# A change to a kernel

A Trainium2 kernel in raw Bass. Each change is traced through the code before it is run; then its result is given, and at the end why.

## The inputs

The reference program's inputs, by name, type and shape:

~~~text
x: float32 [128, 128, 128]
adj: float32 [128, 128, 128]
L0_gnn_W: float32 [128, 128]
L0_gnn_b: float32 [128]
L0_ffn_Wr: float32 [128, 8]
L0_ffn_br: float32 [8]
L0_ffn_ln_g: float32 [8, 128]
L0_ffn_ln_b: float32 [8, 128]
L0_ffn_W1: float32 [8, 128, 512]
L0_ffn_b1: float32 [8, 512]
L0_ffn_W2: float32 [8, 512, 128]
L0_ffn_b2: float32 [8, 128]
~~~

## The kernel

This version passes the check below. Parts that the changes do not touch are left out, as marked.

~~~python
# ... lines 1 to 4 stand in the diff
F32, F16, BF16 = mybir.dt.float32, mybir.dt.float16, mybir.dt.bfloat16
I32, U32, U8 = mybir.dt.int32, mybir.dt.uint32, mybir.dt.uint8
ALU = mybir.AluOpType
ACT = mybir.ActivationFunctionType
AX = mybir.AxisListType
P = 128
EPS = 1e-5
TINY = 1.2e-38
WSCALE = 64.0
GPU = 4
ACT_HI = 10
XN = 4
WB = 16
RING_A, RING_B = 6, 12
AHEAD = 9
HINTS, HINTS_LEFT = 6, 12
WEIGHTS_AT = 16512
def ge(eng, sem, count, most=None):
    if isinstance(count, int) and most is not None:
        count = min(count, most)
    if not isinstance(count, int) or count > 0:
        eng.wait_ge(sem, count)
# ... lines 27 to 46 left out
class Weights:
# ... lines 48 to 51 left out
        self.at, self.order, self.left, self.loaded, self.lists = {}, order, 0, 0, lists
    def load(self):
        flat = self.table[:, :, :].rearrange("o t n -> o (t n)")
        self.eng.load(self.regs, flat[0:1, 2 * self.loaded:2 * self.loaded + 4])
        self.loaded += 2
    def values(self, u):
        if u not in self.at:
            for k, reg in enumerate(self.regs):
                self.at.setdefault(u + k // 2, []).append(self.eng.snap(
                    reg, min_val=0, max_val=7 * self.stride, guaranteed_mod_val=0, out_of_modulus=256))
        return self.at[u]
    def ahead(self):
        for u, n, place in itertools.islice(self.order, HINTS):
# ... lines 65 to 67 left out
    def of(self, u, n, place):
        self.left -= 1
        return self.bytes[:, bass.ds(self.at[u][n] + 2 * place, 2 * P)].bitcast(F16)
# ... lines 71 to 77 left out
def gnn_moe(nc, x, adj, gnn_w, gnn_b, wr, br, ln_g, ln_b, w1, b1, w2, b2, out):
    B, N, D = out.shape
    E, _, H = w1.shape
    HJ = H // P
    TOKENS = B * N
    UNITS = B // GPU
# ... lines 84 to 117 stand in the diff
        ones_tw = sb("ones_tw", [P, P], F16)
        neg_half = sb("neg_half", [P, 4 * GPU])
        iota_e = sb("iota_e", [P, B, E], BF16)
        iota_lo = sb("iota_lo", [P, P, WB], F16)
# ... lines 122 to 124 left out
        round_base = sb("round_base", [P, ROUNDS])
# ... lines 126 to 129 left out
        gnn_v_in = sb("gnn_v_in", [P, P])
        wr_in = sb("wr_in", [P, E])
        wr_sb = sb("wr_sb", [P, LW])
        centre = sb("centre", [P, P])
# ... lines 134 to 160 stand in the diff
        xn = sb("xn", [P, XN, P])
        with ExitStack() as a:
            x_in = sb("x_in", [P, RING_A, GPU, P], where=a)
            adj_in = sb("adj_in", [P, RING_A, GPU, P], where=a)
# ... lines 165 to 181 left out
        slot_i = sb("slot_i", [P, B], I32)
        part_i = sb("part_i", [P, B], I32)
        q_h = sb("q_h", [P, B], F16)
# ... lines 185 to 193 stand in the diff
        sums = by_round[:, 0:ROUNDS * (LISTS + 1)].rearrange("p (n s) -> p n s", n=ROUNDS)
        based = onehot[:, :, :].rearrange("p q c -> p (q c)")[:, 0:ROUNDS * LISTS].rearrange(
# ... lines 196 to 206 stand in the diff
            hi_step = sb("hi_step", [P, 2, ACT_HI, LISTS + 1], F16, where=early)
            hi_ge = sb("hi_ge", [P, 2, LISTS + 1, DVE_HI], F16, where=early)
        tile_row = sb("tile_row", [P, RING_B, ROW])
        xh = sb("xh", [P, 3, P], F16)
        xl = sb("xl", [P, 3, P], F16)
        hid_h = sb("hid_h", [P, 3, 2, HJ, P], F16)
# ... lines 213 to 218 stand in the diff
        adj_ld = [sem(f"adj_ld{r}") for r in range(RING_A)]
# ... lines 220 to 226 stand in the diff
        prep_ps, prep_ok = sem("prep_ps"), sem("prep_ok")
        (stats1_ok, mv1_ok, stats2_ok, mv2_ok, z_ok, y_ok, adjT_ps, adjT_ok, dinv_ok, xs_ok, xd_ok,
         agg_ps, agg_ok, gnn_ps, relu_ok, x1_ok, scale_ok, x1T_ps, x1T_ok, lg_ps, lg_ok) = (sem("a_" + n) for n in (
             "stats1", "mv1", "stats2", "mv2", "z", "y", "adjT_ps", "adjT", "dinv", "xs", "xd",
             "agg_ps", "agg", "gnn_ps", "relu", "x1", "scale", "x1T_ps", "x1T", "lg_ps", "lg"))
        link, pool_link, gap_ok, exp_ok, share_ok, wab_ok, pairs_ok, count_ps, count_ok, total_ps, tiles_ok, tiles_ps = (
            sem("r_" + n) for n in ("link", "pool_link", "gap", "exp", "share", "wab", "pairs", "count_ps", "count",
                                    "total_ps", "tiles", "tiles_ps"))
        before_ok, base_ok, slot_ps = (sem("r_" + n) for n in ("before", "base", "slot_ps"))
        hot_eq, wide_ok = sem("r_hot_eq"), sem("r_wide")
        slot_ok, hot_ok, step_ok, acc_ps, acc_used, list_ok, table_ok = (sem("r_" + n) for n in (
            "slot", "hot", "step", "acc_ps", "acc_used", "list", "table"))
        w1h_ok, w1l_ok, w2h_ok, w2l_ok = (sem("w_" + n) for n in ("w1h", "w1l", "w2h", "w2l"))
        w2s_ok, b1_ok = sem("w_w2s"), sem("w_b1")
# ... lines 241 to 246 stand in the diff
        SMALL = 8
        LEAN = 10
        W_LOAD, W_STEP = UNITS - 1, UNITS + 2
        W1_BANK, W1_FREED = (0, 1, 2, 3, 2, 3, 0, 1), (0, 0, 0, 0, 3, 4, 1, 2)
        CONSTS, SEEDS = 14, 3
# ... lines 252 to 257 left out
        def _(sp):
            def step(t):
# ... lines 260 to 265 left out
                if t.active[STORE]:
                    u, m, r = t.unit(STORE)
                    ge(sp, x1_ok, u + 1)
                    sp.dma_start(pick(rows_u, u)[:, :, 0:D], x1[:, r]).then_inc(rows_st[r], 16)
# ... lines 270 to 273 left out
            def experts_weights(n):
                half = slice(n % 2 * (E // 2), (n % 2 + 1) * (E // 2))
                rows_of = slice(half.start * HJ, half.stop * HJ)
                if n < 2:
                    sp.dma_start(w1_f[:, half, :], w1.rearrange("e p h -> p e h")[:, half, :]).then_inc(w1_ld[n], 16)
# ... lines 279 to 294 stand in the diff
            pool.memset(centre[:, :], -1.0 / D).then_inc(wr_zero, 1)
            pool.memset(ident[:, :], 0.0).then_inc(ident_ok, 1)
            pool.wait_ge(ident_ok, 1)
            pool.affine_select(out=ident[:, :], in_=ident[:, :], compare_op=ALU.not_equal, fill=1.0, base=0,
                               pattern=[[-1, P]], channel_multiplier=1).then_inc(ident_ok, 1)
            pool.wait_ge(wr_zero, 2)
            pool.affine_select(out=centre[:, :], in_=centre[:, :], compare_op=ALU.not_equal, fill=1.0 - 1.0 / D, base=0,
                               pattern=[[-1, P]], channel_multiplier=1).then_inc(wr_zero, 1)
            pool.wait_ge(ident_ok, 2)
            pool.affine_select(out=lean[:, :], in_=ident[:, :], compare_op=ALU.not_equal, fill=-1.0, base=1 - P,
                               pattern=[[0, P]], channel_multiplier=1).then_inc(lean_ok, 1)
# ... lines 306 to 310 left out
            pool.affine_select(out=b1_row[0:E, :, P - 1], in_=b1_row[0:E, :, P - 1], compare_op=ALU.not_equal, fill=1.0,
                               base=0, pattern=[[-1, E]], channel_multiplier=1).then_inc(lean_ok, 1)
# ... lines 313 to 315 left out
            pool.affine_select(out=b1_row[32:32 + E, :, P - 1], in_=b1_row[32:32 + E, :, P - 1],
                               compare_op=ALU.not_equal, fill=1.0, base=0, pattern=[[-1, E]],
                               channel_multiplier=1).then_inc(lean_ok, 1)
# ... lines 319 to 322 left out
            pool.iota(iota_e[...], pattern=[[0, B], [1, E]], base=-E, channel_multiplier=0,
                      allow_small_or_imprecise_dtypes=True).then_inc(pool_ok, 1)
            pool.wait_ge(pool_ok, 2)
            def const(ins):
                ins.then_inc(consts, 1)
            def tables(t):
                if t == SEEDS:
                    pool.memset(before[:, :], 1.0).then_inc(filled, 1)
                    pool.memset(later[:, :], 1.0).then_inc(filled, 1)
                    pool.wait_ge(filled, 2)
                    pool.affine_select(out=before[:, :], in_=before[:, :], compare_op=ALU.is_gt, fill=0.0,
                                       base=0, pattern=[[1, P]], channel_multiplier=-1).then_inc(filled, 1)
                    pool.affine_select(out=later[:, :], in_=later[:, :], compare_op=ALU.is_gt, fill=0.0,
                                       base=0, pattern=[[1, B]], channel_multiplier=-1).then_inc(filled, 1)
                    pool.memset(ones_tw[:, :], 1.0).then_inc(filled, 1)
# ... lines 338 to 345 stand in the diff
                    const(pool.affine_select(out=before[:, :], in_=before[:, :], compare_op=ALU.not_equal, fill=-FAR,
                                             base=0, pattern=[[1, P]], channel_multiplier=-1))
                    const(pool.memset(ones_h[:, :], 1.0))
                    small_ones(((pair_no, [[1, PAIRS]], 0, 0), (low_no, [[1, P]], 0, 0)))
# ... lines 350 to 356 stand in the diff
                for ap, pattern, base, per_row in some:
# ... lines 358 to 364 stand in the diff
                    last = pool.memset(a_ends[:, a:a + 1], float(end))
                const(last)
            def high_biases():
# ... lines 368 to 370 left out
                pool.tensor_scalar(b1_hl[0:E, :], b1_in[0:E, :], WSCALE, None, ALU.mult).then_inc(b1_ok, 1)
                pool.wait_ge(b1_ok, 1)
                pool.tensor_scalar(b1_hl[32:32 + E, :], b1_in[32:32 + E, :], WSCALE, None, ALU.mult).then_inc(b1_ok, 1)
                pool.wait_ge(b1_ok, 2)
                pool.tensor_scalar(b2_h[32:33], b2_in[32:33], WSCALE, None, ALU.mult).then_inc(b2_ok, 1)
# ... lines 376 to 378 left out
            def step(t):
                if t.active[STAT1] or t.active[STAT2]:
                    u, m, r = t.unit(0)
                    cols = slice(0 if t.active[STAT1] else 2 * GPU, 4 * GPU if t.active[STAT2] else 2 * GPU)
# ... lines 383 to 398 left out
            for e in range(E):
                pool.wait_ge(w2s_ok, e + 1)
                pool.tensor_tensor(wts[:, e, W2L:W2L + H], w2_f[:, e, :], wts[:, e, W2H:W2H + H],
                                   ALU.subtract).then_inc(w2l_ok, 1)
            made = [0]
            def then(ins):
                made[0] += 1
                ins.then_inc(pool_link, 1)
                pool.wait_ge(pool_link, made[0])
            s = {n: t[:, :] for n, t in sm.items()}
            pool.wait_ge(share_ok, 1)
            then(pool.tensor_tensor(s["w2"], s["e"], s["w1"], ALU.mult))
            pool.tensor_tensor(s["t1"], s["first"], s["w1"], ALU.mult)
# ... lines 412 to 445 stand in the diff
                act.dma_start(dst, src).then_inc(loaded, 16)
            small(gnn_w_in[:, :], gnn_w, gnn_ld)
            small(gnn_b_col[:, :], gnn_b.rearrange("(d a) -> d a", a=1), gnn_ld)
# ... lines 449 to 520 left out
            for k in range(first, E):
                halves(k)
                some = slice((k - first) * PAIRS // (E - first), (k - first + 1) * PAIRS // (E - first))
# ... lines 524 to 532 left out
            act.activation(counts[:, :], bank[3][:, SCOLS:SCOLS + PAIRS], ACT.Copy).then_inc(count_ok, 1)
            act.activation(iota_lo[:, :, :], low_no[:, :].unsqueeze(2).to_broadcast([P, P, WB]), ACT.Copy).then_inc(wide_ok, 1)
            act.activation(iota_ge[:, :, :], iota_hi[:, :].unsqueeze(2).to_broadcast([P, LISTS + 1, DVE_HI]),
                           ACT.Copy).then_inc(wide_ok, 1)
            act.wait_ge(slot_ok, 1)
            for n in range(ROUNDS):
                for c in range(ACT_HI):
                    ge(act, acc_ps, WB * (n - 2) + c + 1)
                    act.activation(hi_step[:, n % 2, c], iota_hi[:, :], ACT.Sign,
                                   bias=sm["step_bias"][:, WB * n + c:WB * n + c + 1]).then_inc(step_ok, 1)
            act.activation(gelu_first[:, :], neg_half[0:1, 0:1], ACT.Gelu)
# ... lines 544 to 566 stand in the diff
            pe.wait_ge(ident_ok, 2)
            pe.wait_ge(gnn_sum, 3)
            pe.transpose(bank[3][:, 0:P], gnn_v_in[:, :], ident[:, :]).then_inc(prep_ps, 1)
# ... lines 570 to 572 left out
            pe.matmul(bank[4][:, 2 * E:3 * E], centre[:, :], wr_in[:, :], start=True, stop=True).then_inc(prep_ps, 1)
            def step(t):
# ... lines 575 to 581 left out
                if t.active[GNN]:
# ... lines 583 to 586 left out
                    for c in range(GPU):
                        cols = slice(c * P, (c + 1) * P)
# ... lines 589 to 656 left out
            for n in range(8):
                if n % 4 == 0:
                    pe.wait_ge(before_ok, n // 4 + 1)
                if n == 7:
                    inside_graph(n)
                to_slots(SLOT_BANK[n], ones_tw[:, :], from_before[:, graphs(n), :], stop=True).then_inc(slot_ps, 1)
            for n in range(ROUNDS):
                pe.wait_ge(acc_used, n + 1)
                pe.wait_ge(hot_ok, n + 1)
                for c in range(WB):
                    if c < ACT_HI:
                        pe.wait_ge(step_ok, ACT_HI * n + c + 1)
                    hi = hi_step[:, n % 2, c] if c < ACT_HI else hi_ge[:, n % 2, :, c - ACT_HI]
# ... lines 670 to 698 stand in the diff
                return last
            def turn(u):
                pe.wait_ge(xn_ok, u + 1)
                ge(pe, xl_ok, u - 1)
                pe.transpose(bank[4 + u % 2][:, 0:P], xn[:, u % XN], ident[:, :]).then_inc(xT_ps, 1)
            weights.load()
            for _ in range(3):
# ... lines 706 to 736 stand in the diff
        def _(dve):
            dve.wait_ge(gnn_ld, 32)
            dve.tensor_reduce(gnn_u[:, 0:1], gnn_w_in[:, :], AX.X, ALU.add).then_inc(gnn_sum, 1)
            dve.wait_ge(gnn_sum, 1)
            dve.tensor_scalar(gnn_u[:, 1:2], gnn_b_col[:, :], gnn_u[:, 0:1], 1.0 / D, ALU.subtract,
                              ALU.mult).then_inc(gnn_sum, 1)
# ... lines 743 to 824 left out
            def then(ins):
                made[0] += 1
                ins.then_inc(link, 1)
                dve.wait_ge(link, made[0])
# ... lines 829 to 878 left out
            dve.wait_ge(consts, CONSTS)
            dve.wait_ge(wide_ok, 1)
            dve.tensor_tensor(onehot[:, :, :], iota_q[:, :, :],
                              q_h[:, :].unsqueeze(1).to_broadcast([P, PAIRS, B]), ALU.is_equal).then_inc(pairs_ok, 1)
            dve.wait_ge(exp_ok, 1)
            then(dve.tensor_scalar(s["t2"], s["e"], WSCALE, WSCALE, ALU.mult, ALU.add))
            dve.reciprocal(s["w1"], s["t2"]).then_inc(share_ok, 1)
# ... lines 886 to 906 stand in the diff
                                         banks[:, SLOT_BANK[n]:SLOT_BANK[n] + 2, 0:SCOLS].rearrange(
                                             "p n (c q) -> p n c q", q=PAIRS), AX.X, ALU.min)
            then(last)
# ... lines 910 to 917 left out
            def hot(n):
                cols = slice(WB * n, WB * (n + 1))
# ... lines 920 to 927 left out
                dve.tensor_tensor(lo_hot[:, n % 2], lo_hot[:, n % 2],
                                  number[:, :].unsqueeze(1).to_broadcast([P, P, WB]), ALU.mult).then_inc(hot_ok, 1)
            def keep_sums(n):
                dve.wait_ge(acc_ps, WB * n + WB)
                dve.tensor_copy(sums[:, n, :], bank[3 + n % 2][:, 0:LISTS + 1]).then_inc(acc_used, 1)
            dve.wait_ge(wide_ok, 4)
            hot(0)
            for n in range(1, ROUNDS):
# ... lines 936 to 952 stand in the diff
            def numbers(some):
                nexts = slice(some.start + 1, some.stop + 1)
                then(dve.tensor_tensor(found[:, :, some], sums[:, :, nexts], sums[:, :, some], ALU.subtract))
                then(dve.scalar_tensor_tensor(based[:, :, some], found[:, :, some], 0.0,
                                              round_base[:, :].unsqueeze(2).to_broadcast([P, ROUNDS, some.stop - some.start]),
                                              ALU.is_gt, ALU.mult))
                then(dve.scalar_tensor_tensor(found[:, :, some], found[:, :, some], 0.5, based[:, :, some],
                                              ALU.mult, ALU.add))
# ... lines 961 to 970 stand in the diff
                dve.wait_ge(xh_ok, u + 1)
# ... lines 972 to 987 stand in the diff
                ge(dve, xT_ps, u - XN + 1)
                dve.tensor_scalar(xn[:, u % XN, 0:D - 1], tile_row[:, r, 0:D - 1], tile_row[:, r, D + 1:D + 2],
                                  tile_row[:, r, D:D + 1], ALU.subtract, ALU.mult).then_inc(xn_ok, 1)
# ... lines 991 to 1015 stand in the diff
    import concourse.bacc as bacc
    from concourse.bass_utils import run_bass_kernel_spmd
    nc = bacc.Bacc("TRN2", target_bir_lowering=False, num_devices=1)
# ... lines 1019 to 1028 left out
~~~

## The check

Each version is built for the chip and then run in the instruction-level simulator with its race detector on. The run must end, and the outputs must be finite and agree with the reference within bounds. A version can fail by a data race, a semaphore race, a deadlock, NaN or inf, wrong values, a read of memory that it has not written, or a refusal by the build. The simulator fills memory that was never written with NaN and refuses most reads of bytes that still belong to an earlier tile.

## Change 1, to the kernel above

~~~diff
--- before.py
+++ after.py
@@ -1,4 +1,5 @@
 import itertools
+import math
 from contextlib import ExitStack
 import concourse.bass as bass
 from concourse import mybir
@@ -84,34 +85,63 @@
     UW = GPU * P
     PAIRS = E * (E - 1) // 2
     TW = P
-    LISTS = (TOKENS + PAIRS * (TW - 1)) // TW
-    ROW = D + 4
-    PAD_ROW = TOKENS
+    LISTS = TOKENS // TW
+    EXTRAS = PAIRS - 1
+    HEAD = 6
+    TILES = LISTS + EXTRAS
+    ROW = D + 6
+    base_of = [sum(E - 1 - n for n in range(a)) for a in range(E)]
+    pair_of = [(a, b) for a in range(E) for b in range(a + 1, E)]
     ROUNDS = B // WB
     LW = 104
-    FIRST = AHEAD + 3
+    FIRST = HEAD
     DVE_HI = WB - ACT_HI
     FAR = 32768.0
-    LATE = 96
+    LATE, LATE_TOO = 96, 64
     SCOLS = PAIRS * (B // 8)
     W1H, W1L, W2H, W2L, B2 = 0, H, 2 * H, 3 * H, 4 * H
     WPE = 4 * H + D
-    assert N == P and D == P and B == P and H % TW == 0 and P < LISTS <= 2 * P
-    rows = nc.dram_tensor("token_rows", [TOKENS + 1, ROW], F32).ap()
+    assert N == P and D == P and B == P and H % TW == 0 and LISTS == P and TW == D
+    rows = nc.dram_tensor("token_rows", [TOKENS, ROW], F32).ap()
     x_u, adj_u = x, adj
-    rows_u = rows[0:TOKENS, :].rearrange("(u c n) f -> u n c f", c=GPU, n=P)
-    rows_c = rows[0:TOKENS, :].rearrange("(c n) f -> n c f", n=P)
+    rows_u = rows.rearrange("(u c n) f -> u n c f", c=GPU, n=P)
+    rows_c = rows.rearrange("(c n) f -> n c f", n=P)
     out_rows = out.rearrange("b n d -> (b n) d")
+    def list_of(u):
+        return u if u < HEAD else u - EXTRAS if u >= HEAD + EXTRAS else None
+    def extra_of(u):
+        return u - HEAD + 1 if HEAD <= u < HEAD + EXTRAS else None
+    def experts_of(u):
+        if extra_of(u) is None:
+            return (None, None)
+        a, b = pair_of[extra_of(u)]
+        return (a, b) if base_of[a] == extra_of(u) else (b,)
+    def places_of(u):
+        return len(experts_of(u))
+    def is_based(u):
+        return list_of(u) is not None and u >= HEAD
+    def based_until(u):
+        return sum(is_based(v) for v in range(u + 1))
+    def stored_until(u):
+        return sum(is_based(v) for v in range(u % RING_B, u + 1, RING_B))
     with ExitStack() as ctx:
         def sb(name, shape, dt=F32, where=ctx):
             return where.enter_context(nc.sbuf_tensor(name, shape, dt))
         def sem(name):
             return ctx.enter_context(nc.semaphore(name))
         wts = sb("wts", [P, E, WPE], F16)
+        extra = sb("extra", [P, LISTS * D])
+        taken = [0]
+        def shared(shape, dt=F32):
+            cols = math.prod(shape[1:]) // (1 if dt == F32 else 2)
+            ap = extra[0:shape[0], taken[0]:taken[0] + cols]
+            taken[0] += cols
+            ap = ap if dt == F32 else ap.bitcast(dt)
+            return ap if len(shape) == 2 else ap.rearrange("p (m n) -> p m n", m=shape[1])
         ident = sb("ident", [P, P])
-        lean = sb("lean", [P, P])
-        mix = sb("mix", [P, E, P])
-        b1_row = sb("b1_row", [40, E, P], F16)
+        lean = shared([P, P])
+        mix = shared([P, E, P])
+        b1_row = shared([40, E, P], F16)
         ones_2 = sb("ones_2", [P, P], F16)
         before = sb("before", [P, P], F16)
         ones_h = sb("ones_h", [P, P], F16)
@@ -134,27 +164,33 @@
         br_all = sb("br_all", [P, E])
         ln_in = sb("ln_in", [2 * E, P])
         lnT = sb("lnT", [P, 2 * E])
-        b2_in = sb("b2_in", [64, E, D])
-        b2_h = sb("b2_h", [64, E, D], F16)
-        w1_f = sb("w1_f", [P, E, H])
-        w2_f = sb("w2_f", [P, E, H])
-        b1_in = sb("b1_in", [40, H])
+        b2_in = shared([64, E, D])
+        b2_h = shared([64, E, D], F16)
+        w1_f = shared([P, E, H])
+        w2_f = shared([P, E, H])
+        b1_in = shared([40, H])
         b1_hl = sb("b1_hl", [40, H], F16)
         gelu_first = sb("gelu_first", [1, 1])
-        zero_row = sb("zero_row", [1, ROW])
-        iota_q = sb("iota_q", [P, PAIRS, B], F16)
+        iota_q = shared([P, PAIRS, B], F16)
         pair_no = sb("pair_no", [P, PAIRS], F16)
         later = sb("later", [P, B], F16)
         low_no = sb("low_no", [P, P], F16)
         graph_before = sb("graph_before", [P, B, PAIRS], F16)
-        iota_t = sb("iota_t", [P, 2])
+        iota_t = sb("iota_t", [P, 1])
+        pair_ab = sb("pair_ab", [P, 2, PAIRS])
         a_ends = sb("a_ends", [P, E - 1])
-        logits = sb("logits", [P, B, E])
+        logits = shared([P, B, E])
         list_i = sb("list_i", [P, LISTS], I32)
+        extra_i = sb("extra_i", [P, EXTRAS], I32)
+        extra_at = sb("extra_at", [1, PAIRS], I32)
+        pair_if = sb("pair_if", [P, 2, PAIRS])
+        list_hot = sb("list_hot", [P, PAIRS])
+        list_pair = sb("list_pair", [P, 2, LISTS])
         pe_at = sb("pe_at", [1, LISTS + 1, 2], I32)
-        scales = sb("scales", [P, B, 5])
-        wide = sb("r_wide", [P, B, E])
-        mask = sb("mask", [P, B, E], BF16)
+        scales = sb("scales", [P, B, 7])
+        wide = shared([P, B, E])
+        mask = shared([P, B, E], BF16)
+        assert taken[0] <= LISTS * D
         sm = {n: sb(f"r_{n}", [P, B]) for n in
               ("m1", "m2", "i0", "i1", "e", "w1", "w2", "first", "t1", "t2", "a", "b", "q",
                "t3", "slot", "lo", "hi", "step_bias")}
@@ -185,9 +221,14 @@
         onehot = sb("onehot", [P, PAIRS, B], F16)
         slots = sb("slots", [P, PAIRS, B])
         counts = sb("counts", [P, PAIRS], F16)
-        tiles_i = sb("tiles_i", [P, PAIRS], I32)
-        tiles_f = sb("tiles_f", [P, PAIRS])
-        tiles_end = sb("tiles_end", [P, PAIRS])
+        late_count = sb("late_count", [P, PAIRS], F16)
+        totals = sb("totals", [P, PAIRS])
+        ends = sb("ends", [P, PAIRS])
+        start_i = sb("start_i", [P, PAIRS], I32)
+        start_hi = sb("start_hi", [P, PAIRS], I32)
+        start_lo = sb("start_lo", [P, PAIRS], I32)
+        inside = sb("inside", [P, PAIRS])
+        list_at = sb("list_at", [P, PAIRS])
         lo_h = sb("lo_h", [P, B], F16)
         hi_h = sb("hi_h", [P, B], F16)
         by_round = slots[:, :, :].rearrange("p q c -> p (q c)")
@@ -196,11 +237,12 @@
             "p (n s) -> p n s", n=ROUNDS)
         found = by_round[:, ROUNDS * (LISTS + 1):ROUNDS * (2 * LISTS + 1)].rearrange("p (n s) -> p n s", n=ROUNDS)
         list_f = sb("list_f", [P, LISTS])
-        list_t = sb("list_t", [P, LISTS])
-        after = sb("after", [P, 2, PAIRS])
-        q_of = sb("q_of", [P, 2])
-        ta = sb("ta", [P, 2])
-        tb = sb("tb", [P, 2])
+        list_T = sb("list_T", [P, P])
+        after = sb("after", [P, PAIRS])
+        q_of = sb("q_of", [P, 1])
+        ta = sb("ta", [P, 1])
+        tb = sb("tb", [P, 1])
+        along = sb("along", [P, 3, P], F16)
         with ExitStack() as early:
             from_before = sb("from_before", [P, B, PAIRS], F16, where=early)
             lo_hot = sb("lo_hot", [P, 2, P, WB], F16, where=early)
@@ -213,6 +255,8 @@
         hid_l = sb("hid_l", [P, 3, 2, HJ, P], F16)
         part = sb("part", [P, 2, D])
         result = sb("result", [P, RING_B, D])
+        held = sb("held", [P, HEAD, D])
+        gates = sb("gates", [P, 8, 2])
         banks = ctx.enter_context(nc.psum_tensor("banks", [P, 8, 512], F32))
         bank = [banks[:, n, :] for n in range(8)]
         x_ld = [sem(f"x_ld{r}") for r in range(RING_A)]
@@ -220,7 +264,7 @@
         rows_st = [sem(f"rows_st{r}") for r in range(RING_A)]
         small_ld = sem("small_ld")
         w1_ld, w2_ld = ([sem(f"{n}_ld{half}") for half in range(2)] for n in ("w1", "w2"))
-        pad_st, wab_st = sem("pad_st"), sem("wab_st")
+        wab_st = sem("wab_st")
         filled, consts = sem("filled"), sem("consts")
         wr_zero, gnn_ld, gnn_sum = sem("wr_zero"), sem("gnn_ld"), sem("gnn_sum")
         ident_ok, pool_ok, lean_ok = sem("ident_ok"), sem("pool_ok"), sem("lean_ok")
@@ -241,6 +285,11 @@
         mix_ps, mix_ok, b2_ok = sem("w_mix_ps"), sem("w_mix"), sem("w_b2")
         row_ld = [sem(f"row_ld{r}") for r in range(RING_B)]
         out_st = [sem(f"out_st{r}") for r in range(RING_B)]
+        held_st, held_ok, zero_ok, base_row, gate_ok = (sem("b_" + n) for n in (
+            "held_st", "held", "zero", "base_row", "gate"))
+        lists_T_ps, lists_T_ok, extra_ps, extra_list, extra_ok = (sem("x_" + n) for n in (
+            "T_ps", "T", "ps", "list", "sum"))
+        pair_ok, at_ok = (sem("x_" + n) for n in ("pair", "at"))
         (xn_ok, xT_ps, xh_ok, xl_ok, z_ps, hh_ok, hid_ok, hl_ok, y_ps, part_ok, res_ok) = (sem("b_" + n) for n in (
             "xn", "xT_ps", "xh", "xl", "z_ps", "hh", "hid", "hl", "y_ps", "part", "res"))
         STAT1, XD, GNN, SUM, STAT2, TURN, LOGITS, STORE, SCALED = 0, 1, 2, 3, 5, 4, 5, 6, 7
@@ -279,16 +328,14 @@
                 else:
                     sp.dma_start(w2_cols[:, rows_of], w2_rows[:, rows_of]).then_inc(w2_ld[n % 2], 16)
             steps(sp, RING_A, UNITS, STORE, step)
-            sp.wait_ge(consts, CONSTS)
-            sp.dma_start(rows[TOKENS:TOKENS + 1, :], zero_row[:, :]).then_inc(pad_st, 16)
             sp.wait_ge(scale_ok, UNITS)
             sp.wait_ge(wab_ok, 1)
-            sp.dma_start(rows_c[:, :, D:ROW], scales[:, :, 1:5]).then_inc(wab_st, 16)
-            sp.wait_ge(pad_st, 16)
+            sp.dma_start(rows_c[:, :, D:ROW], scales[:, :, 1:7]).then_inc(wab_st, 16)
             sp.wait_ge(wab_st, 16)
             rows_left(sp)
-            for r in range(RING_B):
-                sp.wait_ge(out_st[r], 16 * ((LISTS - r + RING_B - 1) // RING_B))
+            sp.wait_ge(held_st, 16 * HEAD)
+            for u in range(TILES - RING_B, TILES):
+                sp.wait_ge(out_st[u % RING_B], 16 * stored_until(u))
         @block.gpsimd
         def _(pool):
             pool.memset(wr_sb[:, :], 0.0).then_inc(wr_zero, 1)
@@ -338,8 +385,11 @@
                 if t == SEEDS + 1:
                     pool.wait_ge(filled, 5)
                     pool.memset(later[:, LATE:LATE + 1], 1.0).then_inc(filled, 1)
-                    pool.wait_ge(filled, 6)
+                    pool.memset(later[:, LATE_TOO:LATE_TOO + 1], 1.0).then_inc(filled, 1)
+                    pool.wait_ge(filled, 7)
+                    pool.memset(later[LATE_TOO:LATE_TOO + 1, :], 1.0).then_inc(filled, 1)
                     const(pool.memset(later[LATE:LATE + 1, :], 1.0))
+                    pool.wait_ge(filled, 8)
                     pool.wait_ge(consts, 1)
                     const(pool.memset(ones_tw[LATE:LATE + 1, :], float(TW)))
                     pool.wait_ge(consts, 2)
@@ -350,7 +400,7 @@
                 if t == SEEDS + 2:
                     small_ones(((iota_hi, [[1, LISTS + 1]], -1, 0), (number[:, 0:ACT_HI], [[P, ACT_HI]], 1, 1),
                                 (number[:, ACT_HI:WB], [[2 * P, DVE_HI]], 2 * P * ACT_HI + 2, 2),
-                                (round_base, [[WB * P, ROUNDS]], 0, 0), (iota_t, [[P, 2]], 0, 1)))
+                                (round_base, [[WB * P, ROUNDS]], 0, 0), (iota_t, [[1, 1]], 0, P)))
                 if t == SEEDS + 3:
                     last_tables()
             def small_ones(some):
@@ -358,7 +408,10 @@
                     const(pool.iota(ap[...], pattern=pattern, base=base, channel_multiplier=per_row,
                                     allow_small_or_imprecise_dtypes=True))
             def last_tables():
-                const(pool.memset(zero_row[:, :], 0.0))
+                const(pool.iota(pair_ab[:, 1, :], pattern=[[1, PAIRS]], base=1, channel_multiplier=0,
+                                allow_small_or_imprecise_dtypes=True))
+                for a in range(E - 1):
+                    pool.memset(pair_ab[:, 0, base_of[a]:base_of[a + 1]], float(a + 1))
                 const(pool.memset(pe_at[:, :, :], 0))
                 for a in range(E - 1):
                     end = sum(E - 1 - n for n in range(a + 1))
@@ -412,34 +465,62 @@
             then(pool.tensor_tensor(s["t2"], s["first"], s["w2"], ALU.mult))
             pool.tensor_tensor(s["w1"], s["w1"], s["t1"], ALU.subtract)
             then(pool.tensor_tensor(s["w2"], s["w2"], s["t2"], ALU.subtract))
+            pool.tensor_copy(scales[:, :, 5], s["a"])
+            pool.tensor_copy(scales[:, :, 6], q_h[:, :])
             pool.tensor_tensor(scales[:, :, 3], s["w2"], s["t1"], ALU.add)
             pool.tensor_tensor(scales[:, :, 4], s["w1"], s["t2"], ALU.add).then_inc(wab_ok, 1)
+            pool.wait_ge(mix_ps, E)
+            pool.wait_ge(w2l_ok, E)
+            pool.wait_ge(pairs_ok, 1)
+            pool.wait_ge(b1_ok, 3)
+            pool.wait_ge(b2_ok, 3)
+            for n in range(4):
+                pool.memset(extra[:, n * (LISTS // 4) * D:(n + 1) * (LISTS // 4) * D], 0.0).then_inc(zero_ok, 1)
             pool.wait_ge(list_ok, 1)
             pool.wait_ge(wab_st, 16)
-            pool.wait_ge(pad_st, 16)
             rows_left(pool)
-            last_row_at, last_token = pool.to_reg(TOKENS), pool.to_reg(TOKENS - 1)
+            last_token = pool.to_reg(TOKENS - 1)
             def gather(u):
-                r, m = u % RING_B, u // RING_B
+                r = u % RING_B
+                if u == HEAD:
+                    pool.wait_ge(extra_list, 1)
                 ge(pool, res_ok, u - RING_B + 1)
+                at = list_i[:, list_of(u):list_of(u) + 1] if extra_of(u) is None else extra_i[:, u - HEAD:u - HEAD + 1]
                 pool.indirect_dma_start(
                     tile_row[:, r, :], None, rows[:, :],
-                    bass.IndirectOffsetOnAxis(ap=list_i[:, u:u + 1].bitcast(U32), axis=0),
-                    bounds_check=last_row_at, oob_is_err=False).then_inc(row_ld[r], 16)
-            def scatter(u):
-                r, m = u % RING_B, u // RING_B
-                pool.wait_ge(res_ok, u + 1)
+                    bass.IndirectOffsetOnAxis(ap=at.bitcast(U32), axis=0),
+                    bounds_check=last_token, oob_is_err=False).then_inc(row_ld[r], 16)
+            def to_out(n, row, stored):
                 pool.indirect_dma_start(
-                    out_rows, bass.IndirectOffsetOnAxis(ap=list_i[:, u:u + 1].bitcast(U32), axis=0),
-                    result[:, r, :], None,
-                    bounds_check=last_token, oob_is_err=False).then_inc(out_st[r], 16)
+                    out_rows, bass.IndirectOffsetOnAxis(ap=list_i[:, n:n + 1].bitcast(U32), axis=0),
+                    row, None, bounds_check=last_token, oob_is_err=False).then_inc(stored, 16)
+            def base(u):
+                r, n = u % RING_B, list_of(u)
+                if u == HEAD + EXTRAS:
+                    pool.wait_ge(zero_ok, 4)
+                    pool.wait_ge(res_ok, u)
+                pool.wait_ge(row_ld[r], 16 * (u // RING_B + 1))
+                ge(pool, out_st[r], 16 * (stored_until(u) - 1))
+                pool.tensor_tensor(result[:, r], tile_row[:, r, 0:D], extra[:, n * D:(n + 1) * D],
+                                   ALU.add).then_inc(base_row, 1)
+            def held_row(n):
+                pool.tensor_tensor(held[:, n], held[:, n], extra[:, n * D:(n + 1) * D], ALU.add).then_inc(held_ok, 1)
             for u in range(AHEAD):
                 gather(u)
-            pool.wait_ge(list_ok, 3)
-            for u in range(LISTS):
-                if u + AHEAD < LISTS:
+            for u in range(TILES):
+                r, n = u % RING_B, u - HEAD - EXTRAS
+                if u + AHEAD < TILES:
                     gather(u + AHEAD)
-                scatter(u)
+                if 0 <= n < HEAD:
+                    held_row(n)
+                if u + 2 < TILES and is_based(u + 2):
+                    base(u + 2)
+                if is_based(u):
+                    pool.wait_ge(res_ok, u + 1)
+                    to_out(list_of(u), result[:, r], out_st[r])
+                if 0 <= n < HEAD:
+                    pool.wait_ge(held_ok, n + 1)
+                    to_out(n, held[:, n], held_st)
         @block.scalar
         def _(act):
             def small(dst, src, loaded):
@@ -544,23 +625,29 @@
             act.wait_ge(tiles_ps, 1)
             act.wait_ge(consts, CONSTS)
             for n in range(2):
-                last = act.activation(pe_at[:, 0:LISTS, n], bank[0][0:1, 2 * n * P:2 * n * P + LISTS],
+                last = act.activation(pe_at[:, 0:LISTS, n], bank[0][0:1, (1 - n) * P:(2 - n) * P],
                                       ACT.Copy, scale=float(2 * WPE))
             last.then_inc(table_ok, 1)
+            act.activation(list_pair[:, :, :].rearrange("p n l -> p (n l)"), bank[0][:, P:3 * P], ACT.Copy).then_inc(
+                pair_ok, 1)
             def high_x(u):
                 act.wait_ge(xT_ps, u + 1)
                 ge(act, z_ps, u - 2)
                 act.activation(xh[:, u % 3], bank[4 + u % 2][:, 0:P], ACT.Copy).then_inc(xh_ok, 1)
             high_x(0)
             high_x(1)
-            for u in range(LISTS):
-                z = banks[:, 2 * (u % 2):2 * (u % 2) + 2, :].rearrange("p n (j t) -> p n j t", t=P)
+            for u in range(TILES):
+                k = places_of(u)
+                z = banks[:, 2 * (u % 2):2 * (u % 2) + k, :].rearrange("p n (j t) -> p n j t", t=P)
                 act.wait_ge(z_ps, u + 1)
                 ge(act, y_ps, u - 2)
-                act.activation(hid_h[:, u % 3], z, ACT.Gelu, scale=1.0 / WSCALE).then_inc(hh_ok, 1)
+                act.activation(hid_h[:, u % 3, 0:k], z, ACT.Gelu, scale=1.0 / WSCALE).then_inc(hh_ok, 1)
                 act.wait_ge(hh_ok, u + 1)
                 act.activation(z, z, ACT.Gelu, scale=1.0 / WSCALE).then_inc(hid_ok, 1)
-                if u + 2 < LISTS:
+                if u == 0:
+                    act.wait_ge(lists_T_ps, 1)
+                    act.activation(list_T[:, :], bank[5][:, 2 * P:3 * P], ACT.Copy).then_inc(lists_T_ok, 1)
+                if u + 2 < TILES:
                     high_x(u + 2)
         @block.tensor
         def _(pe):
@@ -670,29 +757,30 @@
                     pe.matmul(bank[3 + n % 2][:, 0:LISTS + 1], lo_hot[:, n % 2, :, c], hi,
                               start=(c == 0), stop=(c == WB - 1)).then_inc(acc_ps, 1)
             pe.wait_ge(tiles_ok, 2)
-            for n, t in enumerate((ta, tb)):
-                for col in range(2):
-                    last = pe.matmul(bank[0][0:1, (2 * n + col) * P:(2 * n + col + 1) * P], t[:, col:col + 1],
-                                     ident[:, :], start=True, stop=True)
-            last.then_inc(tiles_ps, 1)
+            pe.matmul(bank[0][:, 0:3 * P], ones_h[:, :], along[:, :, :].rearrange("p n l -> p (n l)"), start=True,
+                      stop=True).then_inc(tiles_ps, 1)
             pe.wait_ge(w1l_ok, E)
             pe.wait_ge(w2l_ok, E)
             pe.wait_ge(b2_ok, 3)
             pe.wait_ge(table_ok, 1)
             def places():
-                for u in range(LISTS + 2):
-                    if u < LISTS:
+                for u in range(TILES + 2):
+                    if u < TILES and list_of(u) is not None:
                         for n in range(2):
                             for j in range(HJ):
-                                yield u, n, W1H + j * P
-                                yield u, n, W1L + j * P
-                    if u >= 2:
+                                yield list_of(u), n, W1H + j * P
+                                yield list_of(u), n, W1L + j * P
+                    if u >= 2 and list_of(u - 2) is not None:
                         for n in range(2):
-                            yield u - 2, n, B2
+                            yield list_of(u - 2), n, B2
                             for j in range(HJ):
-                                yield u - 2, n, W2H + j * P
-                                yield u - 2, n, W2L + j * P
+                                yield list_of(u - 2), n, W2H + j * P
+                                yield list_of(u - 2), n, W2L + j * P
             weights = Weights(pe, pe_at, LISTS, wts, 2 * WPE, W2H, places())
+            def weight(u, n, place):
+                if list_of(u) is not None:
+                    return weights.of(list_of(u), n, place)
+                return wts[:, experts_of(u)[n], place:place + P]
             def mm(out, stationary, moving, start, stop):
                 last = pe.matmul(out, stationary, moving, start=start, stop=stop)
                 weights.used()
@@ -706,31 +794,38 @@
                 weights.ahead()
             turn(0)
             turn(1)
-            for u in range(LISTS + 2):
-                if u < LISTS:
+            for u in range(TILES + 2):
+                if u < TILES:
                     pe.wait_ge(xl_ok, u + 1)
                     ge(pe, hl_ok, u - 1)
-                    for n in range(2):
+                    for n in range(places_of(u)):
                         for j in range(HJ):
                             o = banks[:, 2 * (u % 2) + n, j * P:(j + 1) * P]
-                            high = weights.of(u, n, W1H + j * P)
+                            high = weight(u, n, W1H + j * P)
                             mm(o, high, xh[:, u % 3], True, False)
                             mm(o, high, xl[:, u % 3], False, False)
-                            last = mm(o, weights.of(u, n, W1L + j * P), xh[:, u % 3], False, True)
+                            last = mm(o, weight(u, n, W1L + j * P), xh[:, u % 3], False, True)
                     last.then_inc(z_ps, 1)
-                if u + 2 < LISTS:
+                if u == 0:
+                    pe.wait_ge(list_ok, 2)
+                    pe.transpose(bank[5][:, 2 * P:3 * P], list_f[:, :], ident[:, :]).then_inc(lists_T_ps, 1)
+                if u == 1:
+                    pe.wait_ge(lists_T_ok, 1)
+                    pe.matmul(bank[5][:, 3 * P:3 * P + PAIRS], list_T[:, :], list_hot[:, :], start=True,
+                              stop=True).then_inc(extra_ps, 1)
+                if u + 2 < TILES:
                     turn(u + 2)
                 if u >= 2:
                     v = u - 2
                     pe.wait_ge(hl_ok, v + 1)
                     ge(pe, res_ok, v - 1)
-                    for n in range(2):
+                    for n in range(places_of(v)):
                         o = bank[6 + v % 2][:, n * D:(n + 1) * D]
-                        mm(o, ones_2[:, :], weights.of(v, n, B2), True, False)
+                        mm(o, ones_2[:, :], weight(v, n, B2), True, False)
                         for j in range(HJ):
-                            high = weights.of(v, n, W2H + j * P)
+                            high = weight(v, n, W2H + j * P)
                             mm(o, hid_h[:, v % 3, n, j], high, False, False)
-                            mm(o, hid_h[:, v % 3, n, j], weights.of(v, n, W2L + j * P), False, False)
+                            mm(o, hid_h[:, v % 3, n, j], weight(v, n, W2L + j * P), False, False)
                             last = mm(o, hid_l[:, v % 3, n, j], high, False, j == HJ - 1)
                     last.then_inc(y_ps, 1)
         @block.vector
@@ -886,21 +981,36 @@
             low_of_w1(6)
             low_of_w1(7)
             dve.wait_ge(total_ps, 1)
-            then(dve.tensor_scalar(tiles_i[:, :], bank[3][:, SCOLS + PAIRS:SCOLS + 2 * PAIRS], float(TW - 1), None,
-                                   ALU.add))
-            then(dve.tensor_scalar(tiles_i[:, :], tiles_i[:, :], TW.bit_length() - 1, None, ALU.logical_shift_right))
-            then(dve.tensor_copy(tiles_f[:, :], tiles_i[:, :]))
-            dve.tensor_tensor_scan(tiles_end[:, :], ones_h[:, 0:PAIRS], tiles_f[:, :], 0.0, ALU.mult,
+            then(dve.tensor_copy(totals[:, :], bank[3][:, SCOLS + PAIRS:SCOLS + 2 * PAIRS]))
+            dve.tensor_tensor_scan(ends[:, :], ones_h[:, 0:PAIRS], totals[:, :], 0.0, ALU.mult,
                                    ALU.add).then_inc(tiles_ok, 1)
             dve.wait_ge(tiles_ok, 1)
-            then(dve.tensor_tensor(counts[LATE:LATE + 1, :], tiles_end[LATE:LATE + 1, :], tiles_f[LATE:LATE + 1, :],
-                                   ALU.subtract))
+            dve.tensor_copy(late_count[LATE_TOO:LATE_TOO + 1, :], counts[LATE_TOO:LATE_TOO + 1, :])
+            then(dve.tensor_tensor(start_i[:, :], ends[:, :], totals[:, :], ALU.subtract))
+            dve.tensor_scalar(start_hi[:, :], start_i[:, :], TW.bit_length() - 1, None, ALU.logical_shift_right)
+            then(dve.tensor_scalar(start_lo[:, :], start_i[:, :], TW - 1, None, ALU.bitwise_and))
+            dve.tensor_copy(counts[LATE:LATE + 1, :], start_hi[LATE:LATE + 1, :])
+            then(dve.tensor_copy(counts[LATE_TOO:LATE_TOO + 1, :], start_lo[LATE_TOO:LATE_TOO + 1, :]))
             dve.wait_ge(wide_ok, 2)
             for half in range(2):
                 gs = slice(half * B // 2, (half + 1) * B // 2)
-                dve.tensor_tensor(from_before[:, gs, :], graph_before[:, gs, :],
-                                  counts[:, :].unsqueeze(1).to_broadcast([P, B // 2, PAIRS]),
-                                  ALU.mult).then_inc(before_ok, 1)
+                last = dve.tensor_tensor(from_before[:, gs, :], graph_before[:, gs, :],
+                                         counts[:, :].unsqueeze(1).to_broadcast([P, B // 2, PAIRS]), ALU.mult)
+                if half == 0:
+                    last.then_inc(before_ok, 1)
+            then(last)
+            dve.tensor_tensor(from_before[LATE_TOO:LATE_TOO + 1, LATE, :], counts[LATE_TOO:LATE_TOO + 1, :],
+                              late_count[LATE_TOO:LATE_TOO + 1, :], ALU.add).then_inc(before_ok, 1)
+            def extras_tables():
+                dve.tensor_scalar(inside[:, :], start_lo[:, :], 0.0, None, ALU.is_gt)
+                then(dve.tensor_tensor(list_at[:, :], start_i[:, :], start_lo[:, :], ALU.subtract))
+                dve.tensor_scalar(extra_at[:, :], list_at[0:1, :], float((LISTS - 1) * TW), None, ALU.min).then_inc(at_ok, 1)
+                dve.tensor_scalar(list_hot[:, :], list_at[:, :], float((LISTS - 1) * TW), iota_t[:, 0:1], ALU.min,
+                                  ALU.is_equal)
+                then(dve.tensor_tensor(pair_if[:, :, :], pair_ab[:, :, :],
+                                       inside[:, :].unsqueeze(1).to_broadcast([P, 2, PAIRS]), ALU.mult))
+                then(dve.tensor_scalar(pair_if[:, :, :], pair_if[:, :, :], -1.0, None, ALU.add))
+            extras_tables()
             for n in range(0, 8, 2):
                 dve.wait_ge(slot_ps, n + 2)
                 last = dve.tensor_reduce(s["slot"][:, n * (B // 8):(n + 2) * (B // 8)],
@@ -936,17 +1046,17 @@
                 hot(n)
                 keep_sums(n - 1)
             def tiles_experts():
-                then(dve.tensor_tensor(after[:, :, :], tiles_end[:, :].unsqueeze(1).to_broadcast([P, 2, PAIRS]),
-                                       iota_t[:, :].unsqueeze(2).to_broadcast([P, 2, PAIRS]), ALU.is_le))
-                then(dve.tensor_reduce(q_of[:, :], after[:, :, :], AX.X, ALU.add))
-                then(dve.tensor_scalar(q_of[:, :], q_of[:, :], float(PAIRS - 1), None, ALU.min))
-                then(dve.tensor_tensor(after[:, :, 0:E - 1], a_ends[:, :].unsqueeze(1).to_broadcast([P, 2, E - 1]),
-                                       q_of[:, :].unsqueeze(2).to_broadcast([P, 2, E - 1]), ALU.is_le))
-                then(dve.tensor_reduce(ta[:, :], after[:, :, 0:E - 1], AX.X, ALU.add))
+                then(dve.tensor_scalar(after[:, :], ends[:, :], iota_t[:, 0:1], None, ALU.is_le))
+                then(dve.tensor_reduce(q_of[:, :], after[:, :], AX.X, ALU.add))
+                then(dve.tensor_scalar(after[:, 0:E - 1], a_ends[:, :], q_of[:, 0:1], None, ALU.is_le))
+                then(dve.tensor_reduce(ta[:, :], after[:, 0:E - 1], AX.X, ALU.add))
                 then(dve.tensor_scalar(tb[:, :], ta[:, :], 0.5, -(E - 1.5), ALU.mult, ALU.add))
                 then(dve.tensor_tensor(tb[:, :], tb[:, :], ta[:, :], ALU.mult))
                 then(dve.tensor_tensor(tb[:, :], tb[:, :], q_of[:, :], ALU.add))
-                dve.tensor_scalar(tb[:, :], tb[:, :], 1.0, None, ALU.add).then_inc(tiles_ok, 1)
+                then(dve.tensor_scalar(tb[:, :], tb[:, :], 1.0, None, ALU.add))
+                for n, t in enumerate((tb, ta, q_of)):
+                    last = dve.tensor_scalar(along[:, n, :], ident[:, :], t[:, 0:1], None, ALU.mult)
+                last.then_inc(tiles_ok, 1)
             tiles_experts()
             keep_sums(ROUNDS - 1)
             dve.wait_ge(acc_used, 2 + ROUNDS)
@@ -961,10 +1071,7 @@
             def tokens(some):
                 then(dve.tensor_reduce(list_f[:, some], found[:, :, some].rearrange("p n s -> p s n"), AX.X,
                                        ALU.add))
-                then(dve.tensor_scalar(list_t[:, some], list_f[:, some], 0.0, float(PAD_ROW + 1), ALU.is_equal,
-                                       ALU.mult))
-                dve.scalar_tensor_tensor(list_i[:, some], list_f[:, some], -1.0, list_t[:, some], ALU.add,
-                                         ALU.add).then_inc(list_ok, 1)
+                dve.tensor_scalar(list_i[:, some], list_f[:, some], -1.0, None, ALU.add).then_inc(list_ok, 1)
             numbers(slice(0, FIRST))
             tokens(slice(0, FIRST))
             def low_x(u):
@@ -972,16 +1079,43 @@
                 ge(dve, z_ps, u - 2)
                 dve.tensor_tensor(xl[:, u % 3], bank[4 + u % 2][:, 0:P], xh[:, u % 3],
                                   ALU.subtract).then_inc(xl_ok, 1)
+            def gate(u):
+                r, n = u % RING_B, list_of(u)
+                own = list_pair[:, :, n:n + 1] if n is not None else pair_if[:, :, extra_of(u):extra_of(u) + 1]
+                for k in range(2):
+                    last = dve.scalar_tensor_tensor(gates[:, u % 8, k:k + 1], tile_row[:, r, D + 4 + k:D + 5 + k],
+                                                    own[:, k], tile_row[:, r, D + 2 + k:D + 3 + k], ALU.is_equal, ALU.mult)
+                last.then_inc(gate_ok, 1)
+            places = [dve.alloc_register(f"extra_at{n}") for n in range(3)]
+            extra_row, sums_made = {}, [0]
+            def extras_places(u):
+                j = extra_of(u)
+                if j is not None and j % 3 == 1:
+                    dve.load(places, extra_at[0:1, j:j + 3])
+                    for n, reg in enumerate(places):
+                        at = dve.snap(reg, min_val=0, max_val=(LISTS - 1) * D, guaranteed_mod_val=0, out_of_modulus=D)
+                        extra_row[u + n] = extra[:, bass.ds(at, D)]
             def combine(u):
-                r, m = u % RING_B, u // RING_B
-                y_n = [bank[6 + u % 2][:, n * D:(n + 1) * D] for n in range(2)]
+                r, n = u % RING_B, list_of(u)
+                y_n = [bank[6 + u % 2][:, k * D:(k + 1) * D] for k in range(2)]
+                g = [gates[:, u % 8, k:k + 1] for k in range(2)]
+                dve.wait_ge(gate_ok, u + 1)
+                if n is None:
+                    extras_places(u)
+                    onto, into = extra_row[u], extra_row[u]
+                    ge(dve, res_ok, u)
+                elif is_based(u):
+                    onto, into = result[:, r], result[:, r]
+                    dve.wait_ge(base_row, based_until(u))
+                else:
+                    onto, into = tile_row[:, r, 0:D], held[:, n]
                 dve.wait_ge(y_ps, u + 1)
-                dve.scalar_tensor_tensor(part[:, u % 2], y_n[0], tile_row[:, r, D + 2:D + 3],
-                                         tile_row[:, r, 0:D], ALU.mult, ALU.add).then_inc(part_ok, 1)
-                dve.wait_ge(part_ok, u + 1)
-                ge(dve, out_st[r], 16 * m)
-                dve.scalar_tensor_tensor(result[:, r], y_n[1], tile_row[:, r, D + 3:D + 4],
-                                         part[:, u % 2], ALU.mult, ALU.add).then_inc(res_ok, 1)
+                if places_of(u) == 2:
+                    dve.scalar_tensor_tensor(part[:, u % 2], y_n[0], g[0], onto, ALU.mult, ALU.add).then_inc(part_ok, 1)
+                    dve.wait_ge(part_ok, sum(places_of(v) == 2 for v in range(u + 1)))
+                    dve.scalar_tensor_tensor(into, y_n[1], g[1], part[:, u % 2], ALU.mult, ALU.add).then_inc(res_ok, 1)
+                else:
+                    dve.scalar_tensor_tensor(into, y_n[0], g[1], onto, ALU.mult, ALU.add).then_inc(res_ok, 1)
             def normal_x(u):
                 r = u % RING_B
                 dve.wait_ge(row_ld[r], 16 * (u // RING_B + 1))
@@ -991,25 +1125,34 @@
             numbers(slice(FIRST, LISTS))
             normal_x(0)
             normal_x(1)
-            tokens(slice(FIRST, LISTS // 2))
+            tokens(slice(FIRST, LISTS))
             low_x(0)
             low_x(1)
-            tokens(slice(LISTS // 2, LISTS))
             normal_x(2)
             normal_x(3)
-            for u in range(LISTS):
-                z_u = banks[:, 2 * (u % 2):2 * (u % 2) + 2, :].rearrange("p n (j t) -> p n j t", t=P)
+            dve.wait_ge(pair_ok, 1)
+            dve.wait_ge(at_ok, 1)
+            for u in range(TILES):
+                k = places_of(u)
+                z_u = banks[:, 2 * (u % 2):2 * (u % 2) + k, :].rearrange("p n (j t) -> p n j t", t=P)
+                if u == 1:
+                    dve.wait_ge(extra_ps, 1)
+                    dve.tensor_scalar(extra_i[:, :], bank[5][:, 3 * P + 1:3 * P + PAIRS], -1.0, None,
+                                      ALU.add).then_inc(extra_list, 1)
+                if u == HEAD:
+                    dve.wait_ge(zero_ok, 4)
                 dve.wait_ge(hid_ok, u + 1)
                 ge(dve, y_ps, u - 2)
-                dve.tensor_tensor(hid_l[:, u % 3], z_u, hid_h[:, u % 3], ALU.subtract).then_inc(hl_ok, 1)
-                if u + 2 < LISTS:
+                dve.tensor_tensor(hid_l[:, u % 3, 0:k], z_u, hid_h[:, u % 3, 0:k], ALU.subtract).then_inc(hl_ok, 1)
+                if u + 2 < TILES:
                     low_x(u + 2)
-                if u + XN < LISTS:
+                if u + XN < TILES:
                     normal_x(u + XN)
+                gate(u)
                 if u >= 2:
                     combine(u - 2)
-            combine(LISTS - 2)
-            combine(LISTS - 1)
+            combine(TILES - 2)
+            combine(TILES - 1)
 def kernel(x, adj, L0_gnn_W, L0_gnn_b, L0_ffn_Wr, L0_ffn_br, L0_ffn_ln_g, L0_ffn_ln_b, L0_ffn_W1,
            L0_ffn_b1, L0_ffn_W2, L0_ffn_b2):
     import numpy as np
~~~

### Trace

**Step 1. Inventory, in diff order.**
- Constants: LISTS becomes `TOKENS // TW`; EXTRAS, HEAD, TILES, ROW = D+6, LATE_TOO; helpers `list_of`, `extra_of`, `experts_of`, `is_based`, `stored_until`.
- SBUF: `extra` [P, LISTS*D] overlaid by lean, mix, b1_row, b2_in, b2_h, w1_f, w2_f, b1_in, iota_q, logits, wide, mask; new pair, list, held and gates tensors.
- Semaphores: pad_st removed; held_st, held_ok, zero_ok, base_row, gate_ok, lists_T_ps, lists_T_ok, extra_ps, extra_list, extra_ok, pair_ok, at_ok added.
- SP: pad store removed, row store widened, new final waits.
- Pool: second late row and column, pair_ab, zeroing of `extra`, new gather, base, held_row and to_out.
- ACT: pe_at and list_pair from bank 0, list_T from bank 5, loop over TILES.
- PE: one matmul into bank 0, transpose into bank 5 columns 2P:3P, matmul into bank 5 columns from 3P, extra tiles.
- DVE: start_hi/start_lo, extras_tables, tiles_experts, gate, combine, extra_i read from bank 5.

**Step 2. Numbers.** B = N = D = 128. With E = 8, as the W1_BANK tuple and low_of_w1(7) suggest: PAIRS 28, LISTS 128, EXTRAS 27, TILES 155. Lists 0..5 are tiles 0..5, extras 1..27 are tiles 6..32, lists 6..127 are tiles 33..154. `base_of[7]` is 28, so the last pair_ab memset covers columns 27:28.

**Step 3. Overlay.** If H is 512, the fp32 columns are 128+1024+512+1024+512+4096+4096+512+1792+1024+1024+512 = 16256, below 16384. Is zeroing early? Pool waits mix_ps E, w2l_ok E, pairs_ok 1, b1_ok 3, b2_ok 3 first. The visible onehot read of iota_q raises pairs_ok; b1_in and w2_f are read by Pool itself. Some readers of mix, b1_row, mask and logits are left out. No printed read escapes. The whole SBUF total cannot be formed.

**Step 4. Constant counts.** `filled` is 5, then two column memsets make 7, and row 64 makes 8, which is waited. The zero_row constant is replaced by the pair_ab iota, so consts still ends at 14. The unincremented pair_ab memsets precede the last const on Pool. Pool runs each core's share in order and the increment needs all eight cores, so the final const covers them.

**Step 5. Late rows.** Row 96 holds start_hi with weight 128, row 64 holds start_lo with weight 1. Graph 64 loses its own count in row 64, which matters only to graph 96. `from_before[LATE_TOO:LATE_TOO + 1, LATE, :]` adds late_count there after `then(last)`, and its before_ok is the second, which PE needs at n = 4. Graph 96 lies in half 1. Values stay small enough for F16.

**Step 6. Bank 0 tables.** along is (tb, ta, q). pe_at n=0 reads P:2P (ta), n=1 reads 0:P (tb). list_pair reads P:3P (ta, q). scales columns 5 and 6 (a, q) land at D+4 and D+5, matching gate. Does z(0) overwrite bank 0 before list_pair is read, since PE waits only table_ok? PE also waits xl_ok 1, which follows xh_ok 1 from high_x(0), later than list_pair in ACT's strict FIFO. Ordered.

**Step 7. Extras' values.** start_lo 0 gives inside 0 and pair_if −1, which matches nothing. A start at 16384 clamps to list 127, also inside 0. list_hot compares with iota_t = 128p; extra_at equals 128·list, the column offset for D = 128. Register loads occur at j = 1,4,…,25, last slice 25:28. In range.

**Step 8. Pool loop.** gather(6) waits extra_list, raised in DVE's u = 1, which needs only rows 0..4 loaded before it. No cycle. At Pool u = 31, base(33) waits res_ok 33; combine(32) in DVE's u = 34 needs normal_x(38), and gather(40) is already issued. At u = 33, base(35) precedes the wait for res_ok 34. For u = 45, stored_until is 2, so base waits 16 on out_st[9]. tile_row reuse waits res_ok u−11, and combine follows base_row. Final SP waits match 6 held stores and each slot's last count.

**Step 9. combine.** Extras read and write `extra` after `ge(dve, res_ok, u)`; DVE waits zero_ok 4 at u = HEAD. part_ok is waited at the count of two-place tiles. gates has 8 slots with lag 2. These close.

**Step 10. Weights.** values() snaps by list number. load at loaded = 128 would pass 129 rows, but the caller is left out, so that stays undecided.

**Step 11. Bank 5.** turn(1) writes `bank[4 + u % 2][:, 0:P]`, i.e. bank 5; high_x(1) and low_x(1) read it. In PE's u = 0 the waits are xl_ok 1 and list_ok 2, and then `pe.transpose(bank[5][:, 2 * P:3 * P], list_f...)`. list_ok 2 is raised by DVE before low_x(0). Does anything order low_x(1) before this write? It needs xl_ok 2, which PE waits only at u = 1. So a PE write and a DVE read of bank 5, all quadrants, are unordered. Columns differ, but the Trainium skill's PSUM page says disjoint columns of the same bank and quadrant still collide and that guarding must be by bank and quadrant.

**Step 12. Bank 5 again.** In PE's u = 1, `extra_ps` is raised by the matmul into 3P:3P+28, and turn(3) follows at once, waiting xn_ok 4 (given before DVE's loop) and xl_ok 2 (already met). It writes bank 5 columns 0:P. DVE, after `dve.wait_ge(extra_ps, 1)`, reads `bank[5][:, 3 * P + 1:3 * P + PAIRS]`. No semaphore holds turn(3) until that read ends; extra_list is waited only by Pool. The ACT copy of list_T is held off properly by lists_T_ok before the matmul. The DVE read against turn(3) is therefore a second unordered pair.

**Step 13. Weighing.** Value logic, counts and ring waits hold in the printed lines. The faults are the same-bank accesses on bank 5, first transpose against low_x(1), then turn(3) against the extra_i read. Their bytes are disjoint, so a detector that compares only bytes would let them through; one that compares banks stops there. The forecast is a PSUM bank conflict, with real doubt.

Verdict before the run: it fails with a data race (chance of passing: 42 in 100).

### Result

The version failed with a data race.

~~~text
PsumBankConflict: PSUM bank conflict (core 0): PE WRITE(banks) and the earlier Activation READ(banks) both use PSUM bank 5, partitions 0-31, and nothing orders them: the earlier instruction is Activation instruction #496 and engine PE is only synchronized with Activation instructions through #495.
Prior Instruction I-2225 : ACT Activation wait:S[b_xT_ps]>=2 out=[dt.float16@xh_set+128:[[384, 128], [1, 128]]] in=[dt.float32@banks_set+2560:[[4096, 128], [1, 128]], 0, 1, 0] func=ActivationFunctionType.Copy  update:S[b_xh]++1
Current Instruction I-4549 :  PE Matmult wait:S[r_list]>=2 out=[dt.float32@banks_set+2816:[[4096, 128], [1, 128]]] in=[dt.float32@ident_set:[[128, 128], [1, 128]], dt.float32@list_f_set:[[128, 128], [1, 128]]] start_tensor_calc=True stop_tensor_calc=True is_transpose=True tile_size=(128, 128) tile_position=(0, 0)  update:S[x_T_ps]++1
~~~

## Trying a fix

Step 11 found it: I-4549 is the `list_f` transpose into bank 5; I-2225 (ACT #496) is `high_x(1)`, read beside `low_x(1)`. Waiting `xl_ok` 2 there covers both readers, since `low_x(1)` waits `xh_ok` 2. Step 12's second pair needs `extra_list` 1 before `turn(3)`.

~~~diff
--- before.py
+++ after.py
@@ -809,4 +809,5 @@
                 if u == 0:
                     pe.wait_ge(list_ok, 2)
+                    pe.wait_ge(xl_ok, 2)
                     pe.transpose(bank[5][:, 2 * P:3 * P], list_f[:, :], ident[:, :]).then_inc(lists_T_ps, 1)
                 if u == 1:
@@ -814,4 +815,5 @@
                     pe.matmul(bank[5][:, 3 * P:3 * P + PAIRS], list_T[:, :], list_hot[:, :], start=True,
                               stop=True).then_inc(extra_ps, 1)
+                    pe.wait_ge(extra_list, 1)
                 if u + 2 < TILES:
                     turn(u + 2)
~~~

Both new waits hold PE until the bank 5 readers finish. Neither closes a cycle: `low_x(1)` needs only `turn(1)`, issued before the loop, and the `extra_i` read needs `extra_ps`, raised just before the new wait. DVE reaches it after `low_x(2)`, served by `turn(2)`. No count or space changes. The remaining risk is a fault the first one hid, likely in left-out readers of the overlay or in the weight loads. Chance of passing: 76 in 100.

The patched version passed the check.

The run confirms that the build and the race detector accept both waits; it was not run on a chip. The two waits cure the fault, each asking for just the count that its readers raise. No run tested the `extra_list` wait alone, so its need rests on the code. The patch gives up PE's overlap with `high_x(1)`, `low_x(1)` and the `extra_i` read. The forecast's "needs only" is false: `low_x(1)` also waits `xh_ok` 2. By the code the transpose could also follow PE's `xl_ok` 2 wait at u = 1; that was not run.

## Why change 1 failed

The deciding rule, in the message and the Trainium skill's PSUM page, is that two engines may not touch one bank and quadrant unordered, even at disjoint columns.

Before the change, bank 5 was written in this loop only by `turn`, and each later `turn` waits the `xl_ok` count that `low_x` raises after `high_x` has read the bank.

On a chip nothing forbids the overlap. The page gives PSUM_COLLISION and wrong read data if it occurs. The 24 matmuls of tile 0 before the transpose make it rare in time; not run.

The trace in hindsight. Step 11 decided it: PE holds only xl_ok 1 when it transposes into bank 5. It names both `high_x(1)` and `low_x(1)` as readers but follows only the DVE one. Step 13 is incomplete in "first transpose against low_x(1)": that pair is really unordered, but the pair reported is the one with ACT, which step 13's list of faults leaves out. Recounted and sound: 16256 columns in step 3, and `turn(3)` waiting xl_ok 2 in step 12. That second pair is real by the code; no run reported it, and the patched version orders it. The trace leaves out two more pairs: ACT's copy of `list_T` and `low_x(1)` both read bank 5 unordered, and so do ACT's `high_x(3)` and DVE's `extra_i` read, and the PSUM page counts two reads as a collision too; the `xl_ok` 2 wait before the transpose orders the first pair, the `extra_list` 1 wait before `turn(3)` the second. Step 13's doubt is settled: for two engines in PSUM the checker compares bank and quadrant, not bytes alone. Steps 3 and 10 touched left-out lines; step 2's E = 8 and step 3's H = 512 were assumed.

To carry over. When a change borrows spare columns of a PSUM bank that rotates between engines, list every access to that bank on the other engines and find the semaphore count that orders each new access against it, both the accesses before the new one and those after it, since free columns give no protection within a bank and quadrant.
